# A change to a kernel

A Trainium2 kernel in raw Bass. Each change is traced through the code before it is run; then its result is given, and at the end why.

## The inputs

From the reference program:

~~~python
kernel_name = 'mk_prb_d1_jaxref_r4_eef77a'
_drawn_inputs = setup_inputs
def setup_inputs(seed: int=0):
    np.random.seed(seed)
    _w = jnp.asarray
    def _L0_attn_setup():
        import jax, jax.numpy as jnp
        import numpy as np
        B, T, D, H = (2, 512, 256, 16)
        DH = D // H
        ROPE_BASE = 10000.0
        def _rope(Xh, cos, sin):
            x0 = Xh[..., 0::2]
            x1 = Xh[..., 1::2]
            r0 = cos * x0 - sin * x1
            r1 = sin * x0 + cos * x1
            return jnp.stack((r0, r1), axis=-1).reshape(Xh.shape)
        key = jax.random.key(seed)
        ks = jax.random.split(key, 5)
        s = 1.0 / np.sqrt(D)
        return {'X': jax.random.normal(ks[0], (B, T, D), dtype=jnp.float32), 'W_q': jax.random.normal(ks[1], (D, D), dtype=jnp.float32) * s, 'W_k': jax.random.normal(ks[2], (D, D), dtype=jnp.float32) * s, 'W_v': jax.random.normal(ks[3], (D, D), dtype=jnp.float32) * s, 'W_o': jax.random.normal(ks[4], (D, D), dtype=jnp.float32) * s}
    _L0_attn_in = _L0_attn_setup()
    def _L0_ffn_setup():
        import jax, jax.numpy as jnp
        import numpy as np
        FP8_E4M3_MAX = 448.0
        def fake_quant_fp8(t):
            amax = jnp.max(jnp.abs(t))
            scale = FP8_E4M3_MAX / jnp.maximum(amax, 1e-12)
            q = (t * scale).astype(jnp.float8_e4m3fn).astype(jnp.float32)
            return q / scale
        key = jax.random.key(seed)
        k1, k2, k3 = jax.random.split(key, 3)
        d_in, d_out = (256, 256)
        x = jax.random.normal(k1, (4, 2048, d_in), dtype=jnp.float32)
        weight = jax.random.normal(k2, (d_out, d_in), dtype=jnp.float32) * (1.0 / np.sqrt(d_in))
        bias = jax.random.normal(k3, (d_out,), dtype=jnp.float32) * 0.01
        return {'x': x, 'weight': weight, 'bias': bias}
    _L0_ffn_in = _L0_ffn_setup()
    _d = {'L0_attn_X': _L0_attn_in['X'], 'L0_attn_W_q': _L0_attn_in['W_q'], 'L0_attn_W_k': _L0_attn_in['W_k'], 'L0_attn_W_v': _L0_attn_in['W_v'], 'L0_attn_W_o': _L0_attn_in['W_o'], 'L0_ffn_weight': _L0_ffn_in['weight'], 'L0_ffn_bias': _L0_ffn_in['bias']}
    _x0 = _d['L0_attn_X']
    _d['L0_attn_X'] = jax.random.normal(jax.random.fold_in(jax.random.key(seed), 1), (8, 512, 256), dtype=_x0.dtype)
    del _x0
    return _d
def setup_inputs(seed=0):
    import zlib
    import numpy as np
    out = dict(_drawn_inputs(seed))
    spreads = {}
    factors = {'L0_ffn_bias': 8.0}
    for name, (base, spread) in spreads.items():
        noise = np.random.default_rng([zlib.crc32(name.encode()), seed]).standard_normal(out[name].shape)
        drawn = base * np.exp(spread * noise) if base else spread * noise
        out[name] = jnp.asarray(drawn.astype(out[name].dtype))
    for name, factor in factors.items():
        out[name] = (out[name] * factor).astype(out[name].dtype)
    return out
~~~

## The kernel

This version passes the check below. Parts that the changes do not touch are left out, as marked.

~~~python
from contextlib import ExitStack
import numpy as np
import concourse.bass as bass
from concourse import mybir
F32 = mybir.dt.float32
BF16 = mybir.dt.bfloat16
U32 = mybir.dt.uint32
ALU = mybir.AluOpType
ACT = mybir.ActivationFunctionType
AX = mybir.AxisListType
P = 128
NB, T, D = 8, 512, 256
H, DH = 16, 16
J = DH // 2
NQ = T // P
NC = D // P
HG = 4
NG = H // HG
SLOTS = 5 * NG
PAIR = 2 * T
SCALE = float(DH) ** -0.5
EPS = 1e-5
FP8_MAX = 448.0
NEG = -3.0e38
Q_PARTS = ((0, 1), (0, 1, 2), (0,))
K_PARTS = ((0, 1, 2), (0,), (0, 1))
ROWS = 6 * DH
SHIFT = 2
MAX_BANKS = [[(0, 3, 0)], [(0, 0, 0), (0, 2, P)], [(1, 3, 0)], [(1, 0, 0), (1, 2, P)], [(0, 1, 0), (1, 1, 2 * P)]]
BANKS = H // 2 * len(MAX_BANKS)
ITEMS = H * NQ
ITEMS_UP_TO = [sum(len(MAX_BANKS[i % len(MAX_BANKS)]) for i in range(f + 1)) for f in range(BANKS)]
assert BANKS == 2 * SLOTS and ITEMS_UP_TO[-1] == ITEMS
MISC = [(0, "mt", 1), (0, "qk", 0), (1, "v", 0), (2, "qk", 1), (3, "v", 1), (4, "qk", 2), (5, "o", 0),
        (6, "qk", 3), (7, "o", 1), (8, "o", 2), (8, "o", 3), (10, "at", 0), (11, "mt", 0), (12, "fin", 0),
        (13, "at", 1), (14, "fin", 1), (15, "at", 2), (16, "fin", 2), (17, "at", 3), (19, "fin", 3)]
SHARED_BANK = {(kind, k): i % 2 for i, (_, kind, k) in enumerate(MISC)}
HALVES = 2 * SLOTS
ST_BANK = [i % 3 for i in range(HALVES - 1)] + [1]
ST_BEFORE = [max(j for j in range(-HALVES, i) if ST_BANK[j % HALVES] == ST_BANK[i]) for i in range(HALVES)]
def wait_past(eng, sem, count):
    if not (isinstance(count, int) and count <= 0):
        eng.wait_ge(sem, count)
def each_batch(eng, step, between):
    for n in range(4):
        step(n, n % 2)
        between(n)
    with eng.Fori(2, NB // 2) as i:
        for p in range(2):
            step(2 * i + p, p)
def unit_parts(u, half):
    if u < 2:
        return [(2 * u + half, 0, 0)]
    if u < 4:
        return [(2 * (u - 2) + half, 3, 0), (2 * (u - 2) + half, 1, P)]
    return [(2 * half + i, 2, 2 * P * i) for i in range(2)]
def attention_ffn_block(nc, x, wq, wk, wv, wo, wf, bias, cos, sin, out):
    with ExitStack() as ctx:
        def sb(name, shape, dt=F32):
            return ctx.enter_context(nc.sbuf_tensor(name, shape, dt))
        def pb(name, shape):
            return ctx.enter_context(nc.psum_tensor(name, shape, F32))
        def sem(name):
            return ctx.enter_context(nc.semaphore(name))
        wq_sb = sb("wq_sb", [P, NC, 2, P])
        wk_sb = sb("wk_sb", [P, NC, 2, P])
        wv_sb = sb("wv_sb", [P, NC, D])
        wo_sb = sb("wo_sb", [P, NC, D])
        wf_sb = sb("wf_sb", [P, NC, D])
        wf_q = sb("wf_q", [P, NC, D], BF16)
        bias_sb = sb("bias_sb", [P, D])
        cos_sb = sb("cos_sb", [P, T])
        sin_sb = sb("sin_sb", [P, T])
        ident = sb("ident", [P, P])
        ones2 = sb("ones2", [2, P])
        causal = sb("causal", [P, T])
        xnT = sb("xnT", [P, NC, NB * T])
        xn_v = sb("xn_v", [P, NC, T])
        q_st = sb("q_st", [P, 2, H, T], BF16)
        k_st = sb("k_st", [P, 2, H, T], BF16)
        v_sb = sb("v_sb", [P, NQ, H, 2 * DH])
        prob = [sb(f"prob{u}", [P, PAIR]) for u in range(5)]
        heads = sb("heads", [P, NG, T])
        prod = sb("prod", [P, 4, T])
        rot = sb("rot", [P, 2, T])
        rem = sb("rem", [P, 2, T])
        parts = sb("parts", [P, 2, 3, 2, T], BF16)
        scratch = sb("scratch", [P, 2, T], BF16)
        rowmax = sb("rowmax", [P, H * NQ])
        shift = sb("shift", [H * NQ // 2, SHIFT, P], BF16)
        rden = sb("rden", [P, H])
        attn = sb("attn", [P, NQ, D])
        attnT = sb("attnT", [P, 2, NC, P])
        x_res = sb("x_res", [P, NQ, D])
        xq = sb("xq", [P, NC, T], BF16)
# ... lines 96 to 111 left out
        x_all = q_st[:, :, :, :].rearrange("p a h t -> p (a h t)").bitcast(F32).rearrange(
            "p (b n d) -> p b n d", b=NB, n=NQ)
        xn = [prob[i][:, :].rearrange("p (n d) -> p n d", n=NQ) for i in range(2)]
        qv = sb("qv", [P, NC * T])
        qe = sb("qe", [P, NC * T])
        st_ps = [pb(f"st_ps{i}", [P, T]) for i in range(3)]
        s_ps = [pb(f"s_ps{i}", [P, T]) for i in range(2)]
        o_ps = pb("o_ps", [P, T])
# ... lines 120 to 122 left out
        first_ps = m_ps + s_ps
        qk_dram = nc.dram_tensor("qk_parts", [2, 2, 3, 2, J, H, T], BF16, kind="Internal").ap()
        shift_dram = nc.dram_tensor("shift_rows", [2, SHIFT, H * NQ // 2, P], BF16, kind="Internal").ap()
        w_qk_in = sem("w_qk_in")
        w_in = sem("w_in")
# ... lines 128 to 145 left out
        wquant = sem("wquant")
        wf_scaled = sem("wf_scaled")
        qw_exp = sem("qw_exp")
        wo_scaled = sem("wo_scaled")
        st_full = sem("st_full")
        s_full = sem("s_full")
        full = {k: sem(f"{k}_full") for k in ("qk", "v", "o", "at", "fin", "mt")}
# ... lines 153 to 168 left out
        rotated = sem("rotated")
        hi_done = sem("hi_done")
        rem_done = sem("rem_done")
        mid_done = sem("mid_done")
        low_done = sem("low_done")
# ... lines 174 to 182 left out
        def work(stages):
            stage_of = {2: 1, 1: 2, 0: 3, -1: 4}
            return [(s, kind, k) for s, kind, k in MISC if stage_of[ahead[kind][k]] in stages]
        def rotate(eng, n, w):
            eng.wait_ge(roped, 4 * n + 2 * w + 2)
            wait_past(eng, rem_done, 2 * n + w)
            eng.tensor_tensor(rot[:, 0, :], prod[:, 0, :], prod[:, 2, :], ALU.subtract).then_inc(rotated, 1)
            eng.tensor_tensor(rot[:, 1, :], prod[:, 1, :], prod[:, 3, :], ALU.add).then_inc(rotated, 1)
        def remainder(eng, n, w):
            eng.wait_ge(rotated, 4 * n + 2 * w + 2)
            eng.wait_ge(hi_done, 2 * n + w + 1)
            wait_past(eng, low_done, 2 * n + w)
            eng.tensor_tensor(rem[:, :, :], rot[:, :, :], parts[:, w, 0], ALU.subtract).then_inc(rem_done, 1)
        def low(eng, n, w):
            eng.wait_ge(mid_done, 2 * n + w + 1)
            eng.tensor_tensor(parts[:, w, 2], rem[:, :, :], parts[:, w, 1], ALU.subtract).then_inc(low_done, 1)
        block = ctx.enter_context(nc.Block())
        LOOP = (2, 6)
        def run(eng, iteration):
            every = {1, 2, 3, 4}
            iteration(-1, 1, {2}, set())
            iteration(0, 0, {1, 2, 3}, {1, 2})
            iteration(1, 1, every, {1, 2, 3})
            with eng.Fori(0, (LOOP[1] - LOOP[0]) // 2) as i:
                iteration(2 * i + LOOP[0], 0, every, every)
                iteration(2 * i + LOOP[0] + 1, 1, every, every)
            iteration(6, 0, {2, 3, 4}, every)
            iteration(7, 1, {3, 4}, {2, 3, 4})
            iteration(8, 0, {4}, {3, 4})
        @block.sync
        def _(eng):
            def load_x(n, p):
                wait_past(eng, x_in[p], 8 * (n - p))
                eng.dma_start(x_all[:, bass.ds(n, 1)].rearrange("p a n d -> p (a n) d"),
                              x[bass.ds(n, 1)].rearrange("a (n p) d -> p (a n) d", p=P)).then_inc(x_in[p], 16)
            def load_weights(n):
                if n == 0:
                    for dst, src in ((wq_sb, wq), (wk_sb, wk)):
                        eng.dma_start(dst[:, :, :, :], src.rearrange("(c p) r m -> p c r m", p=P))\
                           .then_inc(w_qk_in, 16)
                    eng.dma_start(cos_sb[:, :], cos).then_inc(w_qk_in, 16)
                    eng.dma_start(sin_sb[:, :], sin).then_inc(w_qk_in, 16)
                elif n == 3:
                    for dst, src in ((wf_sb, wf), (wv_sb, wv), (wo_sb, wo)):
                        eng.dma_start(dst[:, :, :], src.rearrange("(c p) n -> p c n", p=P)).then_inc(w_in, 16)
                    eng.dma_start(bias_sb[:, :], bias.partition_broadcast(P)).then_inc(w_in, 16)
            each_batch(eng, load_x, load_weights)
            def iteration(b, par, stages, before):
                if 3 in stages:
                    shift_rows(b, par, 1)
                if 4 in stages:
                    wait_past(eng, y_out, 16 * (b - 1))
                    eng.dma_start(x_res[:, :, :], x[bass.ds(b - 1, 1)].rearrange("a (n p) d -> p (a n) d", p=P))\
                       .then_inc(res_in, 16)
                if 3 in stages and 2 in stages:
                    eng.wait_ge(full["v"], 2 * (b + 1))
                    eng.dma_start(xn_v[:, :, :], xnT[:, :, bass.ds((b + 1) * T, T)]).then_inc(xnv_in, 16)
                if 1 in stages:
                    query_stacks(b + 2, par, 3 in stages)
                if 2 in stages:
                    shift_rows(b + 1, 1 - par, 0)
                if 1 in stages:
                    key_stacks(b + 2, par, 3 in stages)
                if 4 in stages:
                    eng.wait_ge(fin_done, 4 * b)
                    eng.dma_start(out[bass.ds(b - 1, 1)].rearrange("a (n p) d -> p (a n) d", p=P),
                                  x_res[:, :, :]).then_inc(y_out, 16)
            def qk_view(par, which):
                return qk_dram[par, which].rearrange("t r j h n -> (j h) (t r) n")
            def query_stacks(n, par, busy):
                eng.wait_ge(low_done, 2 * n + 1)
                eng.dma_start(qk_view(par, 0),
                              parts[:, 0].rearrange("p t r n -> p (t r) n")).then_inc(parts_out, 16)
                eng.wait_ge(parts_out, 32 * n + 16)
                if isinstance(n, int) and n < 2:
                    eng.wait_ge(xn_done, NB // 2 * NQ * (n + 1))
                for g in range(2):
                    read_stack(n, par, g, "q", busy)
            def key_stacks(n, par, busy):
                eng.wait_ge(low_done, 2 * n + 2)
                eng.dma_start(qk_view(par, 1),
                              parts[:, 1].rearrange("p t r n -> p (t r) n")).then_inc(parts_out, 16)
                eng.wait_ge(parts_out, 32 * n + 32)
                for g in range(NG):
                    read_stack(n, par, g, "k", busy)
                    if g >= 2:
                        read_stack(n, par, g, "q", False)
            def read_stack(n, par, g, which, busy):
                if busy:
                    eng.wait_ge(st_full, HALVES * (n - 2) + 10 * (g + 1))
                h0 = g * HG
                dst, runs, w = (q_st, Q_PARTS, 0) if which == "q" else (k_st, K_PARTS, 1)
                src = qk_dram[par, w].rearrange("t r j h n -> (t r j) h n")
                row = 0
                for run_ in runs:
                    rows = DH * len(run_)
                    eng.dma_start(dst[row:row + rows, par, h0:h0 + HG, :],
                                  src[DH * run_[0]:DH * run_[0] + rows, h0:h0 + HG, :]).then_inc(stack_in[g], 16)
                    row += rows
            def shift_rows(n, par, half_):
                eng.wait_ge(shift_done, 2 * n + half_ + 1)
                eng.dma_start(shift_dram[half_].rearrange("t a n -> a t n"), shift[:, :, :])\
                   .then_inc(shift_out[half_], 16)
                eng.wait_ge(shift_out[half_], 16 * (n + 1))
                h0 = half_ * (H // 2)
                eng.dma_start(q_st[ROWS:ROWS + SHIFT, par, h0:h0 + H // 2, :],
                              shift_dram[half_].rearrange("t a n -> t (a n)").rearrange(
                                  "t (h n) -> t h n", h=H // 2)).then_inc(shift_in[half_], 16)
# ... lines 291 to 299 left out
        def _(eng):
# ... lines 301 to 309 left out
            def invert(n, p):
                eng.wait_ge(ln_ve, 2 * n + 2)
                wait_past(eng, xn_done, NQ * (n - 1))
                eng.tensor_tensor(rstd[:, p, :], ve[:, p, :], half[:, :], ALU.pow).then_inc(ln_rstd, 1)
                eng.wait_ge(ln_rstd, 2 * n + 1)
                eng.tensor_tensor(shift_x[:, p, :], nmean[:, p, :], rstd[:, p, :], ALU.mult).then_inc(ln_rstd, 1)
            def rotate_second(n):
                if n == 3:
                    rotate(eng, 1, 0)
            each_batch(eng, invert, rotate_second)
            remainder(eng, 1, 0)
            rotate(eng, 1, 1)
            low(eng, 1, 0)
            remainder(eng, 1, 1)
            low(eng, 1, 1)
            def iteration(b, par, stages, before):
                n = b + 2
                def mask(s):
                    u = s % 5
                    if u < 2:
                        ap, pat = prob[u].rearrange("p (h q) -> p h q", h=2)[:, :, 0:P], [[0, 2], [1, P]]
                    elif u < 4:
                        ap = prob[u].rearrange("p (h q) -> p h q", h=2)[:, :, 0:2 * P]
                        pat = [[0, 2], [0, 2], [1, P]]
                    else:
                        ap, pat = prob[u].rearrange("p (h q) -> p h q", h=4)[:, :, 0:P], [[0, 4], [1, P]]
                    eng.wait_ge(exp_done, HALVES * b + 2 * (s + 1))
                    eng.sem_inc(mask_begun)
                    eng.affine_select(out=ap, in_=ap, compare_op=ALU.is_ge, fill=0.0, base=0,
                                      pattern=pat, channel_multiplier=-1).then_inc(masked, 1)
                for s in range(SLOTS):
                    if 3 in stages:
                        mask(s)
                    if 1 in stages:
                        if s in (3, 7):
                            rotate(eng, n, s // 7)
                        if s in (5, 10):
                            remainder(eng, n, s // 10)
                        if s in (8, 13):
                            low(eng, n, s // 13)
                    if 4 in stages:
                        if s == 9:
                            eng.wait_ge(res_in, 16 * b)
                            eng.tensor_tensor(x_res[:, :, :], x_res[:, :, :],
                                              bias_sb[:, None, :].to_broadcast([P, NQ, D]), ALU.add)\
                               .then_inc(res_done, 1)
                        if s == 4:
                            eng.wait_ge(qc_done, b)
                            eng.tensor_tensor(qv[:, :], qv[:, :], qe[:, :], ALU.add).then_inc(qw_done, 1)
                        if s == 6:
                            eng.wait_ge(qw_done, b)
                            wait_past(eng, full["fin"], 4 * (b - 1))
                            eng.tensor_tensor(xq.rearrange("p c t -> p (c t)"), qv[:, :], qe[:, :],
                                              ALU.subtract).then_inc(xq_done, 1)
            nw = NC * D
            eng.wait_ge(wquant, 8)
            eng.tensor_tensor(qv[:, 0:nw], qv[:, 0:nw], qe[:, 0:nw], ALU.add).then_inc(wquant, 1)
            eng.wait_ge(wquant, 9)
            eng.tensor_tensor(wf_q[:, :, :].rearrange("p c n -> p (c n)"), qv[:, 0:nw], qe[:, 0:nw],
                              ALU.subtract).then_inc(wquant, 1)
            eng.memset(v_sb[:, :, :, :], 1.0).then_inc(consts, 1)
            eng.wait_ge(consts, 7)
            eng.memset(k_st[ROWS:ROWS + SHIFT, :, :, :].rearrange("p a h t -> p (a h t)").bitcast(F32),
                       float(np.array([0x3F803F80], np.uint32).view(np.float32)[0])).then_inc(consts, 1)
            eng.wait_ge(consts, 8)
            eng.wait_ge(w_in, 16 * 4)
            run(eng, iteration)
        @block.vector
        def _(eng):
# ... lines 379 to 393 left out
            def largest(n, p):
                eng.wait_ge(xn_done, NQ * (n + 1))
                eng.tensor_reduce(amax[:, bass.ds(n, 1)], xn[p], AX.XY, ALU.max,
                                  apply_absolute_value=True).then_inc(amax_done, 1)
            def rope(n, k, bank):
                r = k % 2
                eng.wait_ge(full["qk"], 4 * n + k + 1)
                if r == 0:
                    wait_past(eng, rotated, 4 * n + k)
                a, c = (prod[:, 0, :], prod[:, 1, :]) if r == 0 else (prod[:, 3, :], prod[:, 2, :])
                eng.tensor_tensor(a, bank[:, :], cos_sb[:, :], ALU.mult)
                eng.tensor_tensor(c, bank[:, :], sin_sb[:, :], ALU.mult).then_inc(roped, 1)
            def rope_first(n):
                if n == 3:
# ... lines 408 to 411 left out
                    rope(0, 2, first_ps[2])
                    rope(0, 3, first_ps[3])
                    remainder(eng, 0, 0)
                    rotate(eng, 0, 1)
                    low(eng, 0, 0)
                    remainder(eng, 0, 1)
                    low(eng, 0, 1)
                    rope(1, 0, first_ps[0])
# ... lines 420 to 425 left out
            def weight_step(s):
                nw = NC * D
                if s == 1:
                    eng.wait_ge(w_in, 16 * 4)
                    eng.tensor_reduce(amax[:, NB:NB + 1], wf_sb[:, :, :], AX.XY, ALU.max,
                                      apply_absolute_value=True).then_inc(amax_done, 1)
# ... lines 432 to 458 left out
            def iteration(b, par, stages, before):
# ... lines 460 to 473 left out
                def norm(qb):
                    bank = shared["o", qb]
                    o = bank[:, :].rearrange("p (h w) -> p h w", h=H)
                    eng.wait_ge(full["o"], 4 * (b - 1) + qb + 1)
                    wait_past(eng, normed, 4 * (b - 1) + qb)
                    eng.reciprocal(rden[:, :, None], o[:, :, DH:DH + 1]).then_inc(recip_done, 1)
                    eng.wait_ge(recip_done, 4 * (b - 1) + qb + 1)
                    if qb == 0:
                        wait_past(eng, full["at"], 4 * (b - 1))
                    eng.tensor_tensor(attn[:, qb, :].rearrange("p (h w) -> p h w", h=H), o[:, :, 0:DH],
                                      rden[:, :, None].to_broadcast([P, H, DH]), ALU.mult).then_inc(normed, 1)
                def finish(qb):
                    bank = shared["fin", qb]
                    eng.wait_ge(full["fin"], 4 * (b - 1) + qb + 1)
                    if qb == 0:
                        eng.wait_ge(res_done, b)
                    eng.scalar_tensor_tensor(out=x_res[:, qb, :], in0=bank[:, 0:D], scalar=both[:, 0:1],
                                             in1=x_res[:, qb, :], op0=ALU.mult, op1=ALU.add)\
                       .then_inc(fin_done, 1)
                def split_max(i):
                    bank = shared["mt", i]
                    n = b + ahead["mt"][i]
                    c = 2 * n + i
                    rows = H * NQ // 2
                    eng.wait_ge(full["mt"], c + 1)
                    wait_past(eng, shift_out[1 - i], 16 * (n + i))
                    eng.tensor_scalar(shift[:, 0, :], bank[0:rows, 0:P], -1.0, None, ALU.mult).then_inc(shift_hi, 1)
                    eng.wait_ge(shift_hi, c + 1)
                    eng.scalar_tensor_tensor(out=shift[:, 1, :], in0=bank[0:rows, 0:P], scalar=-1.0,
                                             in1=shift[:, 0, :], op0=ALU.mult, op1=ALU.subtract)\
                       .then_inc(shift_done, 1)
# ... lines 505 to 523 left out
        def _(eng):
            def normalise(n, p):
                eng.wait_ge(ln_rstd, 2 * n + 2)
                wait_past(eng, amax_done, n - 1)
                wait_past(eng, xn_turned, 2 * n - 2)
                for t in range(NQ):
                    eng.activation(xn[p][:, t, :], x_all[:, bass.ds(n, 1), t, :].rearrange("p a d -> p (a d)"),
                                   ACT.Identity, bias=shift_x[:, p, t:t + 1], scale=rstd[:, p, t:t + 1])\
                       .then_inc(xn_done, 1)
                if not (isinstance(n, int) and n == 0):
                    copy_turned(n - 1, 1 - p)
            def copy_turned(n, p):
                for c in range(NC):
                    eng.wait_ge(xn_turned, 2 * n + c + 1)
                    eng.copy(xnT[:, c, bass.ds(n * T, T)], turn_ps[p][c][:, :]).then_inc(xnT_copied, 1)
            def high(n, w):
                eng.wait_ge(rotated, 4 * n + 2 * w + 2)
                wait_past(eng, parts_out, 32 * n)
                eng.copy(parts[:, w, 0], rot[:, :, :]).then_inc(hi_done, 1)
            def middle(n, w):
                eng.wait_ge(rem_done, 2 * n + w + 1)
                eng.copy(parts[:, w, 1], rem[:, :, :]).then_inc(mid_done, 1)
            def parts_of_first(n):
                if n == 3:
                    for w in range(2):
                        high(0, w)
                        middle(0, w)
                    high(1, 0)
            each_batch(eng, normalise, parts_of_first)
            copy_turned(NB - 1, 1)
            middle(1, 0)
            high(1, 1)
            middle(1, 1)
            nw = NC * D
            eng.wait_ge(wquant, 7)
            eng.mul(qv[:, 0:nw], wf_sb[:, :, :].rearrange("p c n -> p (c n)"), scale[:, 1:2]).then_inc(wf_scaled, 1)
            eng.wait_ge(w_in, 16 * 4)
            eng.mul(wo_sb[:, :, :], wo_sb[:, :, :], scale[:, 0:1]).then_inc(wo_scaled, 1)
            eng.wait_ge(wo_scaled, 1)
            eng.mul(wo_sb[:, :, :], wo_sb[:, :, :], scale[:, 1:2]).then_inc(wo_scaled, 1)
            def iteration(b, par, stages, before):
                n = b + 2
                if 3 in stages and 3 not in before:
                    eng.wait_ge(consts, 7)
                    eng.wait_ge(amax_done, NB)
                if 4 in stages and 4 not in before:
                    eng.wait_ge(wquant, 10)
                def exp(s):
                    g, u = divmod(s, 5)
                    if g > 0 or not isinstance(b, int) or b > 0:
                        eng.wait_ge(pv_done, 12 * b + 3 * (g - 1) + (1, 1, 2, 2, 3)[u])
                    for half in range(2):
                        eng.wait_ge(st_full, 2 * (SLOTS * b + s) + half + 1)
                        eng.activation(prob[u][:, half * T:(half + 1) * T], st_ps[ST_BANK[2 * s + half]][:, :],
                                       ACT.Exp, scale=SCALE).then_inc(exp_done, 1)
                def copy_v(i):
                    bank = shared["v", i]
                    eng.wait_ge(full["v"], 2 * b + i + 1)
                    if i == 0:
                        wait_past(eng, pv_done, 12 * b)
                    eng.copy(v_sb[:, 2 * i:2 * i + 2, :, 0:DH],
                             bank[:, :].rearrange("p (k h w) -> p k h w", k=2, h=H)).then_inc(v_copied, 1)
                def copy_heads(bb, g):
                    eng.wait_ge(pv_done, 12 * bb + 3 * (g + 1))
                    if g == 0:
                        wait_past(eng, full["o"], 4 * bb)
                    eng.copy(heads[:, g, :], o_ps[:, :]).then_inc(heads_copied, 1)
                def copy_at(qb):
                    bank = shared["at", qb]
                    eng.wait_ge(full["at"], 4 * (b - 1) + qb + 1)
                    wait_past(eng, full["fin"], 4 * (b - 1) + max(qb - 1, 0))
                    eng.copy(attnT[:, qb % 2, :, :], bank[:, 0:D].rearrange("p (c n) -> p c n", c=NC))\
                       .then_inc(at_copied, 1)
                for s in range(SLOTS):
                    if 3 in stages:
                        exp(s)
                    if 4 in stages and s == 0:
                        wait_past(eng, xq_done, b - 1)
                        eng.mul(qv[:, :].rearrange("p (c t) -> p c t", c=NC),
                                xnT[:, :, bass.ds((b - 1) * T, T)], scale[:, 0:1]).then_inc(qv_done, 1)
                    if 4 in stages and s == 2:
                        copy_heads(b - 1, NG - 1)
                    for slot, kind, k in work(stages):
                        if slot == s and kind in ("v", "at"):
                            {"v": copy_v, "at": copy_at}[kind](k)
                    if 3 in stages and s in (7, 12, 17):
                        copy_heads(b, s // 5 - 1)
                    if 1 in stages:
                        if s in (4, 9):
                            high(n, s // 9)
                        if s in (7, 12):
                            middle(n, s // 12)
            run(eng, iteration)
        @block.tensor
        def _(eng):
            eng.wait_ge(consts, 6)
            def turn_rows(n, p):
                eng.wait_ge(xn_done, NQ * (n + 1))
                wait_past(eng, xnT_copied, 2 * (n - 1))
                for c in range(NC):
                    for t in range(NQ):
                        mm = eng.transpose(turn_ps[p][c][:, t * P:(t + 1) * P],
                                           xn[p][:, t, c * P:(c + 1) * P], ident[:, :])
                    mm.then_inc(xn_turned, 1)
            def project(n, k, bank):
                w = (wq_sb, wk_sb)[k // 2]
                for c in range(NC):
                    mm = eng.matmul(bank[:, :], w[:, c, k % 2, :], xnT[:, c, bass.ds(n * T, T)],
                                    start=(c == 0), stop=(c == NC - 1))
                return mm
            def project_first(n):
                if n in (1, 3):
                    for k in (range(0, 2), range(2, 8))[n // 2]:
                        if k == 0:
                            eng.wait_ge(w_qk_in, 16 * 4)
                            eng.wait_ge(xnT_copied, 2)
                        if k >= 4:
                            eng.wait_ge(xnT_copied, 4)
                            eng.wait_ge(roped, k - 4 + 1)
                        project(k // 4, k % 4, first_ps[k % 4]).then_inc(full["qk"], 1)
            each_batch(eng, turn_rows, project_first)
            eng.wait_ge(roped, 8)
            def spread_maxima(s):
                if s == 2:
                    eng.wait_ge(amax_done, NB + 3)
                    eng.transpose(o_ps[0:2, 0:P], amax2[:, :], ident[:, :]).then_inc(amax_turned, 1)
                if s == 4:
                    eng.wait_ge(wquant, 2)
                    eng.matmul(o_ps[:, 0:2], ones2[:, :], amax_d[:, :], start=True, stop=True)\
                       .then_inc(amax_turned, 1)
            eng.wait_ge(xnT_copied, 2 * NB)
            def iteration(b, par, stages, before):
# ... lines 656 to 671 left out
                def scores_for_max(f):
                    pair, m = divmod(f, len(MAX_BANKS))
                    if f % (BANKS // NG) == 0:
                        g = f // (BANKS // NG)
                        eng.wait_ge(stack_in[g], 16 * 6 * (n + 1))
                    wait_past(eng, max_done, ITEMS * n + (ITEMS_UP_TO[f - 2] if f >= 2 else ITEMS_UP_TO[f - 2] - ITEMS))
                    for i, qb, col in MAX_BANKS[m]:
                        h = 2 * pair + i
                        mm = eng.matmul(s_ps[f % 2][:, col:col + (qb + 1) * P],
                                        q_st[0:ROWS, 1 - par, h, qb * P:(qb + 1) * P],
                                        k_st[0:ROWS, 1 - par, h, 0:(qb + 1) * P], start=True, stop=True)
                    mm.then_inc(s_full, 1)
                def project_v(i):
                    bank = shared["v", i]
                    if i == 0:
                        eng.wait_ge(xnv_in, 16 * (b + 1))
                    for t in range(2):
                        for c in range(NC):
                            mm = eng.matmul(bank[:, t * D:(t + 1) * D],
                                            xn_v[:, c, (2 * i + t) * P:(2 * i + t + 1) * P],
                                            wv_sb[:, c, :], start=(c == 0), stop=(c == NC - 1))
                    return mm
                def turn_heads(qb):
                    bank = shared["o", qb]
                    eng.wait_ge(heads_copied, 4 * b)
                    for g in range(NG):
                        mm = eng.transpose(bank[:, g * P:(g + 1) * P], heads[:, g, qb * P:(qb + 1) * P],
                                           ident[:, :])
                    return mm
                def turn_attn(qb):
                    bank = shared["at", qb]
                    eng.wait_ge(normed, 4 * (b - 1) + qb + 1)
                    for c in range(NC):
                        mm = eng.transpose(bank[:, c * P:(c + 1) * P], attn[:, qb, c * P:(c + 1) * P],
                                           ident[:, :])
                    return mm
                def outputs(qb):
                    bank = shared["fin", qb]
                    eng.wait_ge(at_copied, 4 * (b - 1) + qb + 1)
                    for c in range(NC):
                        eng.matmul(bank[:, 0:D], attnT[:, qb % 2, c, :], wo_sb[:, c, :],
                                   start=(c == 0), stop=False)
                    if qb == 0:
                        eng.wait_ge(xq_done, b)
                    for c in range(NC):
                        mm = eng.matmul(bank[:, 0:D], xq[:, c, qb * P:(qb + 1) * P], wf_q[:, c, :],
                                        start=False, stop=(c == NC - 1))
                    return mm
                def turn_max(i):
                    bank = shared["mt", i]
                    eng.wait_ge(max_done, ITEMS * (b + ahead["mt"][i]) + ITEMS // 2 * (i + 1))
                    return eng.transpose(bank[0:H * NQ // 2, 0:P],
                                         rowmax[:, H * NQ // 2 * i:H * NQ // 2 * (i + 1)], ident[:, :])
                def pv(bb, g, step):
                    for kb in ((0,), (1, 3), (2,))[step]:
                        if kb == 0:
                            wait_past(eng, heads_copied, 4 * bb + g)
                        if g == 0 and kb < 2:
                            eng.wait_ge(v_copied, 2 * bb + kb + 1)
                        eng.wait_ge(masked, SLOTS * bb + 5 * g + (2, 4, 5)[step])
                        for u in ((0, 1), (2, 3), (4,))[step]:
                            for i, k, col in [(i, k, T * half + col) for half in range(2)
                                              for i, k, col in unit_parts(u, half)]:
                                if k == kb:
                                    mm = eng.matmul(o_ps[32 * i:32 * i + 2 * DH, kb * P:T],
                                                    v_sb[:, kb, g * HG + i, :],
                                                    prob[u][:, col:col + T - kb * P],
                                                    start=(kb == 0), stop=(kb == 2),
                                                    skip_group_check=True)
                    mm.then_inc(pv_done, 1)
                todo = work(stages)
                done_before = work(before)
                def bank_free(at):
                    bank = SHARED_BANK[todo[at][1:]]
                    past = [(b, m) for m in todo[:at] if SHARED_BANK[m[1:]] == bank] or \
                           [(b - 1, m) for m in done_before if SHARED_BANK[m[1:]] == bank]
                    if past:
                        b_, (_, kind, k) = past[-1]
                        done, per = reader[kind]
                        eng.wait_ge(done, per * (b_ + ahead[kind][k]) + k + 1)
                if 3 in stages and 3 not in before:
                    eng.wait_ge(consts, 8)
                    eng.wait_ge(w_in, 16 * 4)
                    eng.wait_ge(wquant, 3)
                if 4 in stages and 4 not in before:
                    eng.wait_ge(wquant, 10)
                    eng.wait_ge(wo_scaled, 2)
                do = {"qk": lambda k: project(b + 2, k, shared["qk", k]), "v": project_v, "o": turn_heads, "at": turn_attn, "fin": outputs,
# ... lines 760 to 781 left out
def kernel(L0_attn_X, L0_attn_W_q, L0_attn_W_k, L0_attn_W_v, L0_attn_W_o, L0_ffn_weight, L0_ffn_bias):
    import concourse.bacc as bacc
    from concourse.bass_utils import run_bass_kernel_spmd
    def turned(w):
        return np.ascontiguousarray(np.asarray(w).T)
    def pairs(w):
        return np.ascontiguousarray(np.asarray(w).reshape(H, J, 2, D).transpose(3, 2, 1, 0).reshape(D, 2, J * H))
# ... lines 789 to 796 left out
    args = [nc.dram_tensor(f"{k}_dram", a.shape, F32, kind="ExternalInput").ap() for k, a in arrays.items()]
    args.append(nc.dram_tensor("out_dram", (NB, T, D), F32, kind="ExternalOutput").ap())
# ... lines 799 to 802 left out
~~~

## The check

Each version is built for the chip and then run in the instruction-level simulator with its race detector on. The run must end, and the outputs must be finite and agree with the reference within bounds. A version can fail by a data race, a semaphore race, a deadlock, NaN or inf, wrong values, a read of memory that it has not written, or a refusal by the build. The simulator fills memory that was never written with NaN and refuses most reads of bytes that still belong to an earlier tile.

## Change 1, to the kernel above

~~~diff
--- before.py
+++ after.py
@@ -4,6 +4,7 @@
 from concourse import mybir
 F32 = mybir.dt.float32
 BF16 = mybir.dt.bfloat16
+F32R = mybir.dt.float32r
 U32 = mybir.dt.uint32
 ALU = mybir.AluOpType
 ACT = mybir.ActivationFunctionType
@@ -25,15 +26,16 @@
 Q_PARTS = ((0, 1), (0, 1, 2), (0,))
 K_PARTS = ((0, 1, 2), (0,), (0, 1))
 ROWS = 6 * DH
+VW = DH + 1
 SHIFT = 2
 MAX_BANKS = [[(0, 3, 0)], [(0, 0, 0), (0, 2, P)], [(1, 3, 0)], [(1, 0, 0), (1, 2, P)], [(0, 1, 0), (1, 1, 2 * P)]]
 BANKS = H // 2 * len(MAX_BANKS)
 ITEMS = H * NQ
 ITEMS_UP_TO = [sum(len(MAX_BANKS[i % len(MAX_BANKS)]) for i in range(f + 1)) for f in range(BANKS)]
 assert BANKS == 2 * SLOTS and ITEMS_UP_TO[-1] == ITEMS
-MISC = [(0, "mt", 1), (0, "qk", 0), (1, "v", 0), (2, "qk", 1), (3, "v", 1), (4, "qk", 2), (5, "o", 0),
-        (6, "qk", 3), (7, "o", 1), (8, "o", 2), (8, "o", 3), (10, "at", 0), (11, "mt", 0), (12, "fin", 0),
-        (13, "at", 1), (14, "fin", 1), (15, "at", 2), (16, "fin", 2), (17, "at", 3), (19, "fin", 3)]
+MISC = [(0, "mt", 1), (0, "v", 0), (1, "qk", 0), (2, "qk", 1), (3, "v", 1), (4, "qk", 2), (5, "o", 0),
+        (6, "o", 1), (6, "qk", 3), (7, "o", 2), (8, "o", 3), (9, "at", 0), (10, "at", 1), (11, "mt", 0),
+        (12, "fin", 0), (13, "at", 2), (14, "fin", 1), (15, "at", 3), (17, "fin", 2), (19, "fin", 3)]
 SHARED_BANK = {(kind, k): i % 2 for i, (_, kind, k) in enumerate(MISC)}
 HALVES = 2 * SLOTS
 ST_BANK = [i % 3 for i in range(HALVES - 1)] + [1]
@@ -62,28 +64,26 @@
             return ctx.enter_context(nc.psum_tensor(name, shape, F32))
         def sem(name):
             return ctx.enter_context(nc.semaphore(name))
-        wq_sb = sb("wq_sb", [P, NC, 2, P])
-        wk_sb = sb("wk_sb", [P, NC, 2, P])
+        w_parts = [sb(f"{name}_parts", [P, 2, NC, 2, P], F32R) for name in ("wq", "wk")]
         wv_sb = sb("wv_sb", [P, NC, D])
         wo_sb = sb("wo_sb", [P, NC, D])
-        wf_sb = sb("wf_sb", [P, NC, D])
         wf_q = sb("wf_q", [P, NC, D], BF16)
         bias_sb = sb("bias_sb", [P, D])
         cos_sb = sb("cos_sb", [P, T])
         sin_sb = sb("sin_sb", [P, T])
         ident = sb("ident", [P, P])
         ones2 = sb("ones2", [2, P])
-        causal = sb("causal", [P, T])
+        causal = sb("causal", [P, T], BF16)
         xnT = sb("xnT", [P, NC, NB * T])
         xn_v = sb("xn_v", [P, NC, T])
         q_st = sb("q_st", [P, 2, H, T], BF16)
         k_st = sb("k_st", [P, 2, H, T], BF16)
-        v_sb = sb("v_sb", [P, NQ, H, 2 * DH])
+        v_sb = sb("v_sb", [P, NQ, H, VW])
         prob = [sb(f"prob{u}", [P, PAIR]) for u in range(5)]
         heads = sb("heads", [P, NG, T])
         prod = sb("prod", [P, 4, T])
         rot = sb("rot", [P, 2, T])
-        rem = sb("rem", [P, 2, T])
+        x_parts = sb("x_parts", [P, 2, NC, T], F32R)
         parts = sb("parts", [P, 2, 3, 2, T], BF16)
         scratch = sb("scratch", [P, 2, T], BF16)
         rowmax = sb("rowmax", [P, H * NQ])
@@ -112,6 +112,9 @@
         x_all = q_st[:, :, :, :].rearrange("p a h t -> p (a h t)").bitcast(F32).rearrange(
             "p (b n d) -> p b n d", b=NB, n=NQ)
         xn = [prob[i][:, :].rearrange("p (n d) -> p n d", n=NQ) for i in range(2)]
+        wq_sb, wk_sb = [prob[2][:, i * NC * D:(i + 1) * NC * D].rearrange("p (c r m) -> p c r m", c=NC, r=2)
+                        for i in range(2)]
+        wf_sb = prob[3][:, 0:NC * D].rearrange("p (c n) -> p c n", c=NC)
         qv = sb("qv", [P, NC * T])
         qe = sb("qe", [P, NC * T])
         st_ps = [pb(f"st_ps{i}", [P, T]) for i in range(3)]
@@ -146,6 +149,10 @@
         wquant = sem("wquant")
         wf_scaled = sem("wf_scaled")
         qw_exp = sem("qw_exp")
+        w_high = sem("w_high")
+        w_split = sem("w_split")
+        x_high = sem("x_high")
+        x_split = sem("x_split")
         wo_scaled = sem("wo_scaled")
         st_full = sem("st_full")
         s_full = sem("s_full")
@@ -183,19 +190,24 @@
         def work(stages):
             stage_of = {2: 1, 1: 2, 0: 3, -1: 4}
             return [(s, kind, k) for s, kind, k in MISC if stage_of[ahead[kind][k]] in stages]
+        def rotated_in(n, w):
+            own = isinstance(n, int) and (n, w) == (0, 1)
+            return heads[:, 0:2, :] if own else rot[:, :, :]
         def rotate(eng, n, w):
             eng.wait_ge(roped, 4 * n + 2 * w + 2)
-            wait_past(eng, rem_done, 2 * n + w)
-            eng.tensor_tensor(rot[:, 0, :], prod[:, 0, :], prod[:, 2, :], ALU.subtract).then_inc(rotated, 1)
-            eng.tensor_tensor(rot[:, 1, :], prod[:, 1, :], prod[:, 3, :], ALU.add).then_inc(rotated, 1)
+            if not (isinstance(n, int) and n == 0):
+                eng.wait_ge(low_done, 2 * n + w)
+            dst = rotated_in(n, w)
+            eng.tensor_tensor(dst[:, 0, :], prod[:, 0, :], prod[:, 2, :], ALU.subtract).then_inc(rotated, 1)
+            eng.tensor_tensor(dst[:, 1, :], prod[:, 1, :], prod[:, 3, :], ALU.add).then_inc(rotated, 1)
         def remainder(eng, n, w):
             eng.wait_ge(rotated, 4 * n + 2 * w + 2)
             eng.wait_ge(hi_done, 2 * n + w + 1)
-            wait_past(eng, low_done, 2 * n + w)
-            eng.tensor_tensor(rem[:, :, :], rot[:, :, :], parts[:, w, 0], ALU.subtract).then_inc(rem_done, 1)
+            buf = rotated_in(n, w)
+            eng.tensor_tensor(buf, buf, parts[:, w, 0], ALU.subtract).then_inc(rem_done, 1)
         def low(eng, n, w):
             eng.wait_ge(mid_done, 2 * n + w + 1)
-            eng.tensor_tensor(parts[:, w, 2], rem[:, :, :], parts[:, w, 1], ALU.subtract).then_inc(low_done, 1)
+            eng.tensor_tensor(parts[:, w, 2], rotated_in(n, w), parts[:, w, 1], ALU.subtract).then_inc(low_done, 1)
         block = ctx.enter_context(nc.Block())
         LOOP = (2, 6)
         def run(eng, iteration):
@@ -218,13 +230,13 @@
             def load_weights(n):
                 if n == 0:
                     for dst, src in ((wq_sb, wq), (wk_sb, wk)):
-                        eng.dma_start(dst[:, :, :, :], src.rearrange("(c p) r m -> p c r m", p=P))\
+                        eng.dma_start(dst, src.rearrange("(c p) r m -> p c r m", p=P))\
                            .then_inc(w_qk_in, 16)
                     eng.dma_start(cos_sb[:, :], cos).then_inc(w_qk_in, 16)
                     eng.dma_start(sin_sb[:, :], sin).then_inc(w_qk_in, 16)
                 elif n == 3:
-                    for dst, src in ((wf_sb, wf), (wv_sb, wv), (wo_sb, wo)):
-                        eng.dma_start(dst[:, :, :], src.rearrange("(c p) n -> p c n", p=P)).then_inc(w_in, 16)
+                    for dst, src in ((wf_sb, wf), (wv_sb[:, :, :], wv), (wo_sb[:, :, :], wo)):
+                        eng.dma_start(dst, src.rearrange("(c p) n -> p c n", p=P)).then_inc(w_in, 16)
                     eng.dma_start(bias_sb[:, :], bias.partition_broadcast(P)).then_inc(w_in, 16)
             each_batch(eng, load_x, load_weights)
             def iteration(b, par, stages, before):
@@ -318,8 +330,8 @@
                     rotate(eng, 1, 0)
             each_batch(eng, invert, rotate_second)
             remainder(eng, 1, 0)
+            low(eng, 1, 0)
             rotate(eng, 1, 1)
-            low(eng, 1, 0)
             remainder(eng, 1, 1)
             low(eng, 1, 1)
             def iteration(b, par, stages, before):
@@ -338,15 +350,19 @@
                     eng.affine_select(out=ap, in_=ap, compare_op=ALU.is_ge, fill=0.0, base=0,
                                       pattern=pat, channel_multiplier=-1).then_inc(masked, 1)
                 for s in range(SLOTS):
+                    if 1 in stages and s == 0:
+                        eng.wait_ge(x_high, n - 1)
+                        eng.tensor_tensor(x_parts[:, 1], xnT[:, :, bass.ds(n * T, T)],
+                                          x_parts[:, 0].bitcast(F32), ALU.subtract).then_inc(x_split, 1)
                     if 3 in stages:
                         mask(s)
                     if 1 in stages:
-                        if s in (3, 7):
-                            rotate(eng, n, s // 7)
+                        if s in (7, 13):
+                            low(eng, n, s // 13)
+                        if s in (3, 8):
+                            rotate(eng, n, s // 8)
                         if s in (5, 10):
                             remainder(eng, n, s // 10)
-                        if s in (8, 13):
-                            low(eng, n, s // 13)
                     if 4 in stages:
                         if s == 9:
                             eng.wait_ge(res_in, 16 * b)
@@ -361,6 +377,9 @@
                             wait_past(eng, full["fin"], 4 * (b - 1))
                             eng.tensor_tensor(xq.rearrange("p c t -> p (c t)"), qv[:, :], qe[:, :],
                                               ALU.subtract).then_inc(xq_done, 1)
+            for w, (parts_of, raw) in enumerate(zip(w_parts, (wq_sb, wk_sb))):
+                eng.wait_ge(w_high, w + 1)
+                eng.tensor_tensor(parts_of[:, 1], raw, parts_of[:, 0].bitcast(F32), ALU.subtract).then_inc(w_split, 1)
             nw = NC * D
             eng.wait_ge(wquant, 8)
             eng.tensor_tensor(qv[:, 0:nw], qv[:, 0:nw], qe[:, 0:nw], ALU.add).then_inc(wquant, 1)
@@ -539,10 +558,10 @@
             def high(n, w):
                 eng.wait_ge(rotated, 4 * n + 2 * w + 2)
                 wait_past(eng, parts_out, 32 * n)
-                eng.copy(parts[:, w, 0], rot[:, :, :]).then_inc(hi_done, 1)
+                eng.copy(parts[:, w, 0], rotated_in(n, w)).then_inc(hi_done, 1)
             def middle(n, w):
                 eng.wait_ge(rem_done, 2 * n + w + 1)
-                eng.copy(parts[:, w, 1], rem[:, :, :]).then_inc(mid_done, 1)
+                eng.copy(parts[:, w, 1], rotated_in(n, w)).then_inc(mid_done, 1)
             def parts_of_first(n):
                 if n == 3:
                     for w in range(2):
@@ -554,6 +573,8 @@
             middle(1, 0)
             high(1, 1)
             middle(1, 1)
+            for parts_of, raw in zip(w_parts, (wq_sb, wk_sb)):
+                eng.copy(parts_of[:, 0], raw).then_inc(w_high, 1)
             nw = NC * D
             eng.wait_ge(wquant, 7)
             eng.mul(qv[:, 0:nw], wf_sb[:, :, :].rearrange("p c n -> p (c n)"), scale[:, 1:2]).then_inc(wf_scaled, 1)
@@ -566,8 +587,12 @@
                 if 3 in stages and 3 not in before:
                     eng.wait_ge(consts, 7)
                     eng.wait_ge(amax_done, NB)
+                    eng.wait_ge(w_split, 2)
                 if 4 in stages and 4 not in before:
                     eng.wait_ge(wquant, 10)
+                def split_x():
+                    wait_past(eng, full["qk"], 4 * n)
+                    eng.copy(x_parts[:, 0], xnT[:, :, bass.ds(n * T, T)]).then_inc(x_high, 1)
                 def exp(s):
                     g, u = divmod(s, 5)
                     if g > 0 or not isinstance(b, int) or b > 0:
@@ -595,6 +620,8 @@
                     eng.copy(attnT[:, qb % 2, :, :], bank[:, 0:D].rearrange("p (c n) -> p c n", c=NC))\
                        .then_inc(at_copied, 1)
                 for s in range(SLOTS):
+                    if 1 in stages and s == 0:
+                        split_x()
                     if 3 in stages:
                         exp(s)
                     if 4 in stages and s == 0:
@@ -604,14 +631,14 @@
                     if 4 in stages and s == 2:
                         copy_heads(b - 1, NG - 1)
                     for slot, kind, k in work(stages):
-                        if slot == s and kind in ("v", "at"):
+                        if kind in ("v", "at") and s == slot + (kind == "v"):
                             {"v": copy_v, "at": copy_at}[kind](k)
                     if 3 in stages and s in (7, 12, 17):
                         copy_heads(b, s // 5 - 1)
                     if 1 in stages:
-                        if s in (4, 9):
-                            high(n, s // 9)
-                        if s in (7, 12):
+                        if s in (4, 10):
+                            high(n, s // 10)
+                        if s in (6, 12):
                             middle(n, s // 12)
             run(eng, iteration)
         @block.tensor
@@ -625,11 +652,18 @@
                         mm = eng.transpose(turn_ps[p][c][:, t * P:(t + 1) * P],
                                            xn[p][:, t, c * P:(c + 1) * P], ident[:, :])
                     mm.then_inc(xn_turned, 1)
-            def project(n, k, bank):
+            def project_whole(n, k, bank):
                 w = (wq_sb, wk_sb)[k // 2]
                 for c in range(NC):
                     mm = eng.matmul(bank[:, :], w[:, c, k % 2, :], xnT[:, c, bass.ds(n * T, T)],
                                     start=(c == 0), stop=(c == NC - 1))
+                return mm
+            def project(n, k, bank):
+                eng.wait_ge(x_split, n - 1)
+                terms = [(wp, xp, c) for wp, xp in ((0, 0), (0, 1), (1, 0)) for c in range(NC)]
+                for i, (wp, xp, c) in enumerate(terms):
+                    mm = eng.matmul(bank[:, :], w_parts[k // 2][:, wp, c, k % 2, :], x_parts[:, xp, c, :],
+                                    start=(i == 0), stop=(i == len(terms) - 1))
                 return mm
             def project_first(n):
                 if n in (1, 3):
@@ -640,7 +674,7 @@
                         if k >= 4:
                             eng.wait_ge(xnT_copied, 4)
                             eng.wait_ge(roped, k - 4 + 1)
-                        project(k // 4, k % 4, first_ps[k % 4]).then_inc(full["qk"], 1)
+                        project_whole(k // 4, k % 4, first_ps[k % 4]).then_inc(full["qk"], 1)
             each_batch(eng, turn_rows, project_first)
             eng.wait_ge(roped, 8)
             def spread_maxima(s):
@@ -733,7 +767,7 @@
                             for i, k, col in [(i, k, T * half + col) for half in range(2)
                                               for i, k, col in unit_parts(u, half)]:
                                 if k == kb:
-                                    mm = eng.matmul(o_ps[32 * i:32 * i + 2 * DH, kb * P:T],
+                                    mm = eng.matmul(o_ps[32 * i:32 * i + VW, kb * P:T],
                                                     v_sb[:, kb, g * HG + i, :],
                                                     prob[u][:, col:col + T - kb * P],
                                                     start=(kb == 0), stop=(kb == 2),
@@ -753,6 +787,7 @@
                     eng.wait_ge(consts, 8)
                     eng.wait_ge(w_in, 16 * 4)
                     eng.wait_ge(wquant, 3)
+                    eng.wait_ge(w_split, 2)
                 if 4 in stages and 4 not in before:
                     eng.wait_ge(wquant, 10)
                     eng.wait_ge(wo_scaled, 2)
~~~

### Trace

1. Hunks in order.
 - Header: `F32R`, `VW = 17`, a reordered `MISC`, hence new `SHARED_BANK` parities for the two shared PSUM banks.
 - Tensors: `w_parts` and `x_parts` (F32R) added; `wq_sb`, `wk_sb`, `wf_sb`, `rem` dropped as tensors; `causal` bf16; `v_sb` width 17.
 - Aliases: `wq_sb`/`wk_sb` on `prob[2]`, `wf_sb` on `prob[3]`.
 - Semaphores `w_high`, `w_split`, `x_high`, `x_split`.
 - `rotated_in`, `rotate`, `remainder`, `low`: in place on `rot`, or on `heads[:, 0:2, :]` for (0,1); waits changed.
 - Sync: DMA destinations become views.
 - GpSimd: order of `low(1,0)`/`rotate(1,1)`, `x_parts[:, 1]`, slots 3/5/7/8/10/13, weight remainders.
 - Scalar: weight copies, `split_x`, `copy_v` one slot later, `high` at 4/10, `middle` at 6/12.
 - Tensor: `project_whole`, three-term `project`, 17-row `pv`, `w_split` wait.

2. Space, bytes per partition, printed tensors. `w_parts` 8192, wv+wo 4096, wf_q+bias 2048, cos+sin 4096, ident+ones2 1024, causal 1024: 20480. xnT 32768, xn_v 4096, q_st and k_st 65536, v_sb 4352, prob 20480, heads 8192, prod 8192, rot 4096, x_parts 8192: 176384. parts 12288, scratch 2048, rowmax 256, shift 512, rden 64, attn 4096, attnT 2048, x_res 4096, xq 2048, qv and qe 8192: 212032. The Trainium skill gives about 208 KiB usable per partition, about 212,800. That leaves about 800 bytes for lines 96 to 111, which are left out. The visible names there (`ve`, `rstd`, `nmean`, `shift_x`, `half`, `amax`, `scale`, `amax2`, `amax_d`, `both`) index a few values each. Net growth is 1280 bytes. The total stays unproved, with no printed overflow.

3. Do the 17-row writes leave bad data? `o_ps[32 * i:32 * i + VW, ...]` writes rows 0-16 of each quadrant, while `eng.copy(heads[:, g, :], o_ps[:, :])` reads all 128. The definition of `turn_ps` is in the omitted lines 120 to 122. Eight banks exist: three `st_ps`, two `s_ps`, `o_ps`, and apparently two `m_ps`, since `first_ps = m_ps + s_ps` is indexed to 3. `turn_rows` needs four more while `first_ps` is live, which leaves `st_ps` and `o_ps`. On that reading the transposes filled every row and column of `o_ps` with finite numbers. `norm` reads only columns `0:DH` and `DH:DH + 1`, so the leftovers are discarded. The denominator is column 16, set to 1.0 by the `v_sb` memset and untouched by `copy_v`.

4. Accumulation at M=17: the skill says `first_mm` clears whole quadrants of the bank. Each head owns quadrant i, and kb=0 starts over columns 0:512, so the groups stay apart.

5. Aliased weights: can `exp` overwrite them early? `prob[2]` is first written by Exp at b=0, s=2. PE readers in `project_whole` finish before `full["qk"]` 8, which `rope` waits on; `roped` 8 gates `rotate(1,1)`, and `rotated` 8 gates scalar's `high(1,1)`. GpSimd's reads end with `w_split` 2, waited on by scalar before stage 3. `prob[3]`: scalar itself does the `wf_scaled` multiply, after `wquant` 7. The vector reduction feeds that scale through partly omitted `weight_step`. `xn` uses only `prob[0]` and `prob[1]`. The loads go into bytes with no printed earlier user.

6. Startup rotation. Vector writes (0,0) in `rot` and (0,1) in `heads`, so neither needs an earlier `low`. GpSimd `rotate(1,0)` waits `low_done` 2, both vector lows, and these precede `rope(1,0)` in vector's printed order. GpSimd then runs remainder(1,0), low(1,0), rotate(1,1), which waits `low_done` 3. Scalar runs high(1,0), middle(1,0), high(1,1), middle(1,1). low(1,0) needs `mid_done` 3, that needs `rem_done` 3, that needs `hi_done` 3: no cycle. The old order, with rotate(1,1) ahead of low(1,0), would have blocked; the swap matches the wait.

7. In-place remainder: `high` has read `rot` before it (`hi_done`), `middle` reads afterwards (`rem_done`), and `low` follows `mid_done`. The next `rotate` waits on `low_done`, so dropping the `rem` waits loses nothing. `heads` is next written by `copy_heads(0,0)`; vector's low(0,1) reaches scalar through `low_done` 2, `rotate(1,0)`, `rotated` 6 and high(1,0).

8. Loop, n=b+2. GpSimd: rotate 3, remainder 5, low 7, rotate 8, remainder 10, low 13. Scalar: high 4, middle 6, high 10, middle 12. At s=10 GpSimd waits for high, which scalar issues after exp(10) and any slot-10 `copy_at`. Every pair runs forward.

9. `x_parts` counts. Stage 1 runs for b=0..5, n=2..7. At n=2, `split_x` waits `full["qk"]` 8, met at startup; `x_high` becomes 1 and GpSimd waits n-1=1; PE waits `x_split` 1. A middle trip n=4 waits 16, 3 and 3; n=7 waits 28, 6 and 6. Overwriting `x_parts` waits for PE's last projection, which itself waited for GpSimd's subtract. Each semaphore has one incrementing engine.

10. Could slot 0 of GpSimd stall PE in a circle? PE's qk0 at slot 1 needs the subtract, which follows GpSimd's mask(19) of b-1 and scalar's exp(19). Exp(19) needs scores of b-1 and `pv_done` 12(b-1)+9, both from group 2 or earlier. Neither printed wait leads back to qk0.

11. New banks: mt1 0, v0 1, qk0 0, qk1 1, v1 0, qk2 1, o0 0, o1 1, qk3 0, o2 1, o3 0, at0 1, at1 0, mt0 1, fin0 0, at2 1, fin1 0, at3 1, fin2 0, fin3 1. `bank_free` derives its waits from this list. qk1 at slot 2 now waits for copy_v(0), which waits `pv_done` 12b. Is pv(b-1,3,2) issued before qk1? That placement is in omitted lines 760 to 781. Formerly v1 at slot 3 carried that dependency, so the margin shrinks by one slot. `copy_v(0)` itself stays at scalar slot 1.

12. `copy_v(1)` moves to s=4, after exp(4). pv(b,0,1) waits `v_copied` 2b+2 and `masked` 20b+4. It hangs only if PE issues it before scores(4), a placement not printed. exp(7) is the first to need that pv, so room exists.

13. Later kinds: copy_heads(b,0) at s=7 waits `full["o"]` 4b, from o3 at slot 8. o3's bank waits for rope(n,3), whose pair waits on PE's qk2 and qk3 (slots 4 and 6, before 8) and on GpSimd's slot 3 rotate. copy_at(2) needs fin0 (slot 12 before 13) and copy_at(3) needs fin1 (14 before 15). These close.

14. Operands: both matmul operands of `project` are F32R and every write to them is through an F32R destination, by scalar copy or GpSimd subtract in SBUF. High×high, high×low and low×high keep the product close to fp32. NEG lies inside the bf16 range for `causal`, whose writer is omitted.

15. Weighing: no printed race, count error or unwritten read was found. What remains is the margin of about 800 bytes and the unseen place of pv against qk1. The riskiest new access is the exp write over the weight views in `prob[2]`, closed by scalar's `eng.wait_ge(w_split, 2)`. The forecast is a pass.

Verdict before the run: it passes the check (chance of passing: 80 in 100).

### Result

The version passed the check.

## Why change 1 passed

A near version deadlocked:

~~~text
DeadlockException: Deadlock detected!
simulate(): machine quiescent with 42 timeline(s) still parked — deadlock:
  core 0 I-1734: parked on SemWait { wait: SyncWait { sync_type: semaphore, id: 135, ant_name: Some("s_full"), wait_mode: sem_ge_imm, wait_value: Some(63), wait_reg: None }, receive_overhead_ns: 11 }
  core 0 I-178: parked on SemWait { wait: SyncWait { sync_type: semaphore, id: 162, ant_name: Some("low_done"), wait_mode: sem_ge_imm, wait_value: Some(5), wait_reg: None }, receive_overhead_ns: 0 }
[cut]
~~~

From that version to this one (the hunks that bear on the fault; 10 others are left out):

~~~diff
--- before.py
+++ after.py
@@ -345,17 +351,17 @@
                                       pattern=pat, channel_multiplier=-1).then_inc(masked, 1)
                 for s in range(SLOTS):
+                    if 1 in stages and s == 0:
+                        eng.wait_ge(x_high, n - 1)
+                        eng.tensor_tensor(x_parts[:, 1], xnT[:, :, bass.ds(n * T, T)],
+                                          x_parts[:, 0].bitcast(F32), ALU.subtract).then_inc(x_split, 1)
                     if 3 in stages:
                         mask(s)
                     if 1 in stages:
-                        if s == 0:
-                            eng.wait_ge(x_high, n - 1)
-                            eng.tensor_tensor(x_parts[:, 1], xnT[:, :, bass.ds(n * T, T)],
-                                              x_parts[:, 0].bitcast(F32), ALU.subtract).then_inc(x_split, 1)
-                        if s in (3, 7):
-                            rotate(eng, n, s // 7)
+                        if s in (7, 13):
+                            low(eng, n, s // 13)
+                        if s in (3, 8):
+                            rotate(eng, n, s // 8)
                         if s in (5, 10):
                             remainder(eng, n, s // 10)
-                        if s in (8, 13):
-                            low(eng, n, s // 13)
                     if 4 in stages:
                         if s == 9:
~~~

The easiest place to break was sharing one `rot` for rotation, remainder and low term. `rotate` now waits `low_done` at `2 * n + w`, so from batch 1 on the second rotation of a batch needs that batch's first `low`, and GpSimd issues both in one queue.

The passing version issues `low` under `if s in (7, 13):` and then `rotate` under `if s in (3, 8):`. At n=2, `low(2,0)` raises `low_done` to 5 at s=7, and `rotate(2,1)` asks for 5 at s=8. `middle` at s=6 feeds that `low`.

The near version has `rotate` at `s in (3, 7)` and `low` at `s in (8, 13)`. At b=0, the first stage-1 trip, GpSimd waits at s=7 for `low_done` 5, which only its own later instruction can raise. The message shows I-178 parked on exactly 5. Two instructions ask for that value, GpSimd's rotation and the sync queue's `query_stacks(2, ...)`; the message does not say which of them I-178 is, but the same cause holds back both. Masks from s=8 on never issue, so PV and the scores stop; `s_full` 63, bank 22 of n=1, is likely a downstream wait.

The rule, from the code: one in-order queue must issue the increment before the wait that needs it.

On a chip. No chip run of this version is shown, and a pass in the simulator leaves that open.

The trace in hindsight. The forecast was right. Steps 6 to 8 decided it: step 6 worked the ordering out for startup, and step 8 listed "low 7, rotate 8" for the loop, without setting that pair against `low_done` 2n+1.

Step 10 is false in "both from group 2 or earlier". `pv_done` 12(b-1)+9 does cover groups 0 to 2, but exp(19) also waits `st_full` for slot 19, which is group 3, since 19 = 3*5+4.

Steps 2, 3, 11 and 12 rested on left-out lines. The result settles for the checker that the tensors fit, that rows 17 to 31 do no harm, and that `pv` precedes the waits that need it.

To carry over. When a change makes two stages share one buffer and adds a wait on the later stage's semaphore, check for each queue that the instruction giving that count is issued before the waiting one, in the startup code and in the loop separately.
